# A change to a kernel

A Trainium2 kernel in raw Bass. Each change is traced through the code before it is run; then its result is given, and at the end why.

## The inputs

From the reference program:

~~~python
kernel_name = 'mk_gnn_resnorm_d4_gnn_r64_1dfcb5'
~~~

The reference program's inputs, by name, type and shape:

~~~text
x: float32 [100000, 64]
src: int32 [50000]
dst: int32 [50000]
edge_type_200: int32 [50000]
edge_weight: float32 [50000]
L0_gnn_relation_embed: float32 [200, 64]
L0_gnn_W_h: float32 [64, 256]
L0_gnn_W_t: float32 [64, 256]
L0_gnn_W_r: float32 [64, 256]
L0_gnn_att_h: float32 [4, 64]
L0_gnn_att_t: float32 [4, 64]
L0_gnn_att_r: float32 [4, 64]
L0_gnn_W_o: float32 [256, 64]
L1_gnn_W: float32 [64, 64]
L1_gnn_b: float32 [64]
L1_gnn_gamma: float32 [64]
L1_gnn_beta: float32 [64]
L2_gnn_W: float32 [3, 64, 64]
L2_gnn_bias: float32 [64]
L3_gnn_W_lin: float32 [64, 64]
L3_gnn_b_lin: float32 [64]
L3_gnn_eps: float32 [1]
L3_gnn_W1: float32 [64, 64]
L3_gnn_gamma: float32 [64]
L3_gnn_beta: float32 [64]
L3_gnn_W2: float32 [64, 64]
~~~

## The kernel

This version passes the check below. Parts that the changes do not touch are left out, as marked.

~~~python
from contextlib import ExitStack, contextmanager
import concourse.bass as bass
from concourse import mybir
P = 128
N = 100000
E = 50000
D = 64
H = 4
R = 200
BLK = 256
NBLK = 392
NP = BLK * NBLK
J = NP // P
TILES = 392
EP = TILES * P
# ... lines 16 to 75 left out
def recycle(nc):
    nc.clear_and_free_semaphores(SPENT)
    SPENT.clear()
    nc.all_engine_barrier()
# ... lines 80 to 83 left out
    def sb(name, shape, dt=F32):
        return ctx.enter_context(nc.sbuf_tensor(name, shape, dt))
# ... lines 86 to 99 left out
    t.turned = sb("turned", [Q, 3, 4, BLK])
# ... lines 101 to 126 left out
def histogram(nc, t, lo, hi):
    with ExitStack() as ctx:
        def sb(name, shape, dt=F32):
            return ctx.enter_context(nc.sbuf_tensor(name, shape, dt))
# ... lines 131 to 185 left out
        def _(pe_):
# ... lines 187 to 210 left out
            for k, source in enumerate((node[:, 0], cnt[:, 1], node[:, 1])):
                for g in range(4):
                    pe_.wait_ge(chain, 26 if k == 0 else 26 + 4 * (k - 1) + g + 1)
                    for m in range(2):
                        ins = nc.tensor.transpose(ps[0:Q, 4 + g, m * P:(m + 1) * P],
                                                  source[:, m, g * Q:(g + 1) * Q], t.ident[:])
# ... lines 217 to 231 left out
def make_keys(nc, t, key, w, lo, hi, y, flip, arrays):
    with ExitStack() as ctx:
        def sb(name, shape, dt=F32):
            return ctx.enter_context(nc.sbuf_tensor(f"mk_{name}", shape, dt))
# ... lines 236 to 249 left out
        def _(sp):
            for n, a in enumerate(arrays[0:3]):
# ... lines 252 to 284 left out
def order_keys(nc, t, key, w, y, z, flip, raw):
    with ExitStack() as ctx:
        def sb(name, shape, dt=F32):
            return ctx.enter_context(nc.sbuf_tensor(f"ok_{name}", shape, dt))
# ... lines 289 to 295 left out
        chain, turned, back = sem("chain"), sem("turned"), sem("back")
# ... lines 297 to 313 left out
        def _(dve):
# ... lines 315 to 317 left out
            def exchange(split, d, source=None):
                a, b = split(side(c.n) if source is None else source[:], d)
                if source is not None:
# ... lines 321 to 369 left out
        def _(sp):
# ... lines 371 to 376 left out
            for o in range(2):
                rows = t.ordered[o, 0:EP].rearrange("(p j) -> p j", p=P)
                after = t.ordered[o, TILES:TILES + EP].rearrange("(p j) -> p j", p=P)
                sp.dma_start(raw[:, o, 1:TILES + 1], rows).then_inc(loaded, 16)
                sp.dma_start(raw[:, o, TILES + 1:TILES + 2], after[:, 0:1], allow_slow_non_contiguous=True).then_inc(loaded, 16)
                sp.dma_start(raw[1:P, o, 0:1], rows[0:P - 1, TILES - 1:TILES], allow_slow_non_contiguous=True).then_inc(loaded, 16)
            sp.wait_ge(loaded, 96)
def read_keys(nc, t, raw):
    with ExitStack() as ctx:
# ... lines 386 to 388 left out
        chain = ctx.enter_context(semaphore(nc, "rk_chain"))
# ... lines 390 to 414 left out
        def sb(name, shape, dt=F32):
            return ctx2.enter_context(nc.sbuf_tensor(name, shape, dt))
# ... lines 417 to 429 left out
    def sb(name, shape, dt=F32):
        return ctx.enter_context(nc.sbuf_tensor(name, shape, dt))
# ... lines 432 to 464 left out
def segment_scan(nc, t, name, factor, adds, outs, reverse, biggest=False):
    C = len(adds)
# ... lines 467 to 471 left out
    with ExitStack() as ctx:
        ends = ctx.enter_context(nc.sbuf_tensor(f"{name}_ends", [P, 2, C], F32))
        across = ctx.enter_context(nc.sbuf_tensor(f"{name}_across", [C, 4, P], F32))
        into = ctx.enter_context(nc.sbuf_tensor(f"{name}_into", [P, C], F32))
        whole = ctx.enter_context(nc.sbuf_tensor(f"{name}_whole", [P, 1], F32))
        ps = ctx.enter_context(nc.psum_tensor(f"{name}_ps", [P, 3, 512], F32))
        chain = ctx.enter_context(semaphore(nc, f"{name}_chain"))
        turned = ctx.enter_context(semaphore(nc, f"{name}_turned"))
        block = ctx.enter_context(nc.Block())
        @block.vector
        def _(dve):
# ... lines 483 to 498 left out
            c.link(nc.vector.tensor_copy(into[:], ps[:, 2, 0:C]))
            for k in range(C):
                c.link(nc.vector.tensor_tensor_scan(way(outs[k]), way(factor), way(adds[k]), into[:, k:k + 1],
# ... lines 502 to 509 left out
def to_tiles(nc, t, name, rows, outs):
    F = len(rows)
    with ExitStack() as ctx:
# ... lines 513 to 515 left out
        turned = ctx.enter_context(semaphore(nc, f"{name}_turned"))
# ... lines 517 to 536 left out
def edge_fields(nc, t):
    with ExitStack() as ctx:
        def sb(name, shape, dt=F32):
            return ctx.enter_context(nc.sbuf_tensor(name, shape, dt))
# ... lines 541 to 554 left out
        with ExitStack() as c2:
            ps = c2.enter_context(nc.psum_tensor("field_ps", [P, 3, 512], F32))
            chain = c2.enter_context(semaphore(nc, "field_chain"))
# ... lines 558 to 560 left out
            turned = c2.enter_context(semaphore(nc, "firsts_turned"))
# ... lines 562 to 584 left out
            def _(dve):
# ... lines 586 to 591 left out
                for k, runs in enumerate((t.runs_s, t.runs_t)):
                    nc.vector.tensor_tensor(runs[:, 1:TILES], keys[:, k, 2:TILES + 1], keys[:, k, 1:TILES], ALU.is_equal)
                    c.link(nc.vector.memset(runs[:, 0:1], 0.0))
                for k, (last, put) in enumerate(((t.last_s, t.put_s), (last_t, t.put_t))):
# ... lines 596 to 612 left out
                for k, (span, node) in enumerate(((t.span_s, t.fix_node_s), (t.span_t, t.fix_node_t))):
                    first, after = keys[:, k, 1:2], keys[:, k, TILES + 1:TILES + 2]
# ... lines 615 to 623 left out
                    c.link(nc.vector.tensor_tensor(a, first, after, ALU.is_equal))
# ... lines 625 to 635 left out
    with ExitStack() as ctx:
        tmp = ctx.enter_context(nc.sbuf_tensor("dinv_tmp", [P, 2, TILES], F32))
        chain = ctx.enter_context(semaphore(nc, "dinv_chain"))
        root = ctx.enter_context(semaphore(nc, "dinv_root"))
# ... lines 640 to 664 left out
def weights(nc, ctx, t, w):
    def sb(name, shape, dt=F32):
        return ctx.enter_context(nc.sbuf_tensor(name, shape, dt))
# ... lines 668 to 686 left out
    with ExitStack() as c2:
# ... lines 688 to 705 left out
        def part(table, m):
            return table.rearrange("(p j) w -> p j w", p=P)[:, m * (J // XC):(m + 1) * (J // XC), :]
# ... lines 708 to 716 left out
        for h in (0, 1):
            half = slice(h * D, (h + 1) * D)
            loads.append((wo4[half], w["L0_gnn_W_o"].rearrange("(h k) d -> k h d", h=H)))
            for n, a in enumerate((w["L1_gnn_W"], w["L2_gnn_W"][0], w["L2_gnn_W"][2], w["L3_gnn_W1_T"], w["L3_gnn_W2_T"])):
                loads.append((stack[half, n, :], a))
            for n, a in enumerate((w["L1_gnn_b"], w["L2_gnn_bias"], w["L3_gnn_b_lin"])):
                loads.append((brow[0:1, n, half], a))
            for n, a in enumerate((w["L3_gnn_gamma"], w["L3_gnn_beta"])):
                loads.append((t.gb3[half, n:n + 1], a.rearrange("o d -> d o")))
            for n, a in enumerate((w["L0_gnn_att_h"], w["L0_gnn_att_t"], w["L0_gnn_att_r"])):
# ... lines 727 to 823 left out
def edge_scores(nc, t, x):
    with ExitStack() as ctx:
        def sb(name, shape, dt=F32):
            return ctx.enter_context(nc.sbuf_tensor("sc_" + name, shape, dt))
# ... lines 828 to 843 left out
        gathered, turned, xt_ready = sems("gathered"), sems("turned"), sems("xt_ready")
# ... lines 845 to 886 left out
        def _(act):
            @skewed(act, PAIRS, 1)
            def _(ago):
                for i, u in ago(1):
                    for q in range(4):
# ... lines 892 to 894 left out
                        for b, (lo, hi) in enumerate(parts):
# ... lines 896 to 899 left out
                    for b, (lo, hi) in enumerate(parts):
# ... lines 901 to 903 left out
        def _(dve):
# ... lines 905 to 908 left out
            def _(ago):
                for i, u in ago(0):
# ... lines 911 to 913 left out
                    for b, (lo, hi) in enumerate(parts):
# ... lines 915 to 927 left out
        def _(pe):
            @skewed(pe, PAIRS, 1)
            def _(ago):
# ... lines 931 to 937 left out
                for i, u in ago(1):
                    pe.wait_ge(xt_ready[u], i + 1)
                    def project(q):
# ... lines 941 to 943 left out
                        for b, (lo, hi) in enumerate(parts):
# ... lines 945 to 947 left out
                    def score(q):
# ... lines 949 to 952 left out
                        for b, (lo, hi) in enumerate(parts):
# ... lines 954 to 965 left out
                    for b, (lo, hi) in enumerate(parts):
# ... lines 967 to 970 left out
def edge_softmax(nc, t):
    with ExitStack() as ctx:
        def sb(name, shape, dt=F32):
            return ctx.enter_context(nc.sbuf_tensor("sm_" + name, shape, dt))
# ... lines 975 to 1012 left out
        with ExitStack() as c2:
            chain = c2.enter_context(semaphore(nc, "sm_chain"))
# ... lines 1015 to 1021 left out
def edge_pass(nc, t, name, kind, runs, span, fix, table=None, idx=None, put=None, target=None):
    heads = kind in ("heads", "heads_out")
    W = H * D if heads else D
    G = table.shape[1] if table is not None else 0
    O = target.shape[1]
    turned = kind in ("heads_out", "cheb2")
    C = {"heads_out": 2, "cheb2": 1}.get(kind, 0)
# ... lines 1029 to 1033 left out
    banks = kind == "heads" and table is not None
    with ExitStack() as ctx:
        def sb(n, shape, dt=F32):
            return ctx.enter_context(nc.sbuf_tensor(f"{name}_{n}", shape, dt))
# ... lines 1038 to 1051 left out
        if table is not None:
            got = sb("got", [P, RING, CT, G])
        if heads and table is not None:
# ... lines 1055 to 1092 left out
        def _(pool):
            def gather(n):
# ... lines 1095 to 1103 left out
                for c in range(CT):
                    at = bass.IndirectOffsetOnAxis(idx[:, n * CT + c:n * CT + c + 1], 0)
                    if heads:
                        pool.indirect_dma_start(out=got[:, u, c, :], out_offset=None, in_=table, in_offset=at,
                                                bounds_check=EP - 1, oob_is_err=False).then_inc(gathered[u], 16)
                    else:
                        pool.indirect_dma_start(out=got[:, u, c, :], out_offset=None, in_=table, in_offset=at
# ... lines 1111 to 1118 left out
            if table is None:
                payload_rows(nc, t, t.raw, 1, range(UNDER_HOP), t.got_t)
            if table is not None:
# ... lines 1122 to 1151 left out
        def _(dve):
# ... lines 1153 to 1156 left out
            if heads and table is not None:
# ... lines 1158 to 1161 left out
            def _(ago):
                for i, u in ago(0):
                    at = bass.ds(order(i, u) * CT, CT)
                    if table is not None:
# ... lines 1166 to 1168 left out
                    if heads:
# ... lines 1170 to 1172 left out
                        if table is None:
# ... lines 1174 to 1208 left out
                    if kind == "gin":
                        dve.wait_ge(gt_done, order(i, u) + 1)
                        wait(dve, lin_done, order(i, u) - 1)
                        for b, (lo, hi) in enumerate(parts):
# ... lines 1213 to 1252 left out
        def _(act):
            if kind == "gin":
                act.dma_start(lin[D:D + 1, :], t.b_lin).then_inc(setup, 16)
            if heads and table is not None:
# ... lines 1257 to 1260 left out
            def _(i):
                for u in range(RING):
# ... lines 1263 to 1270 left out
                    if heads and table is not None:
# ... lines 1272 to 1282 left out
                    if turned:
                        act.wait_ge(rt_done, order(i, u) + 1)
                        past(act, product, i, u, 1)
                        for m in range(C):
                            for b, (lo, hi) in enumerate(parts):
# ... lines 1288 to 1332 left out
def attention(nc, t):
    recycle(nc)
    tables = (t.edges_a, t.edges_b)
    edge_pass(nc, t, "hop0", "heads", t.runs_s, t.span_s, t.fix_edge, target=tables[0])
    for k in range(1, 4):
        recycle(nc)
        a, b = tables[(k - 1) % 2], tables[k % 2]
        edge_pass(nc, t, f"hop{k}", "heads", t.runs_s, t.span_s, t.fix_edge, table=a, idx=t.next_col, target=b)
    recycle(nc)
    edge_pass(nc, t, "hop4", "heads_out", t.runs_s, t.span_s, t.fix_node_s, table=tables[1], idx=t.next_col, put=t.put_s, target=t.sum0)
T = 14
# ... lines 1344 to 1346 left out
def chunk(table, i, u, width=D):
    return table[0:NP, :].rearrange("(p j) w -> p j w", p=P)[:, bass.ds((i * 2 + u) * T, T), 0:width]
# ... lines 1349 to 1352 left out
def dense_pass(nc, t, name, kind, src, add, weight, outs, bias=None, x1=None):
    gathered_in = kind in ("round", "join")
    with ExitStack() as ctx:
        def sb(n, shape, dt=F32):
            return ctx.enter_context(nc.sbuf_tensor(f"{name}_{n}", shape, dt))
# ... lines 1358 to 1370 left out
        if bias is not None:
            biases = 2 if kind == "join" else 1
# ... lines 1373 to 1375 left out
        banks = 1 if kind == "join" else 2
# ... lines 1377 to 1379 left out
        turned, gt_ready, product = sems("turned"), sems("gt_ready"), sems("product")
# ... lines 1381 to 1384 left out
        if kind == "join":
# ... lines 1386 to 1400 left out
        deep = {"first": 5, "cheb": 5, "round": 7, "join": 9}[kind]
        @block.sync
        def _(sp):
            @skewed(sp, STEPS, deep)
            def _(ago):
# ... lines 1406 to 1414 left out
                if kind == "join":
# ... lines 1416 to 1440 left out
        def _(pool):
# ... lines 1442 to 1446 left out
            @skewed(pool, STEPS, SHIFT if kind != "join" else JOIN + 1)
            def _(ago):
# ... lines 1449 to 1456 left out
                if gathered_in:
                    for i, u in ago(SHIFT):
                        pool.wait_ge(scaled[u], i + 1)
                        nc.gpsimd.tensor_tensor(v[:, u], v[:, u], per_feature((beta if kind == "join" else t.beta1)[:]),
# ... lines 1461 to 1467 left out
        def _(dve):
            if bias is not None:
                c = Chain(dve, bias_chain)
                if kind == "join":
# ... lines 1472 to 1475 left out
                    blocks += [(grow[:, q], t.rows[0:1, bias, q], t.gamma1[0:1], gmean[0:1, 2 + n:3 + n])
                               for n, (_, q) in enumerate(halves)]
# ... lines 1478 to 1501 left out
            @skewed(dve, STEPS, {"first": SHIFT, "cheb": NORM, "round": SHIFT, "join": JOIN}[kind])
            def _(ago):
# ... lines 1504 to 1508 left out
                if kind == "join":
# ... lines 1510 to 1528 left out
                for i, u in ago(NORM):
# ... lines 1530 to 1536 left out
                    if kind == "join":
# ... lines 1538 to 1568 left out
                if kind == "join":
# ... lines 1570 to 1581 left out
        def _(pe):
            if bias is not None:
                ins = nc.tensor.matmul(ps_t[0:3, 0, 0:P], t.ones[0:1, 0:3], t.rows[0:1, bias, :], start=True, stop=True)
                if kind == "join":
# ... lines 1586 to 1590 left out
            def _(ago):
                for i, u in ago(TURN):
# ... lines 1593 to 1596 left out
                    if kind == "join":
# ... lines 1598 to 1604 left out
                for i, u in ago(PROD):
# ... lines 1606 to 1615 left out
                    if kind == "join":
# ... lines 1617 to 1620 left out
                    if kind == "join":
# ... lines 1622 to 1624 left out
        def _(act):
            @skewed(act, STEPS, JOIN if kind == "join" else NORM)
            def _(ago):
# ... lines 1628 to 1630 left out
                if kind == "join":
# ... lines 1632 to 1634 left out
                for i, u in ago(TURN):
                    act.wait_ge(turned[u], i + 1)
                    wait(act, (g_product if kind == "join" else product)[u], i)
# ... lines 1638 to 1647 left out
                if kind == "join":
# ... lines 1649 to 1652 left out
def node_degrees(nc, t):
    with ExitStack() as c2:
# ... lines 1655 to 1657 left out
        chain = c2.enter_context(semaphore(nc, "deg_chain"))
        root = c2.enter_context(semaphore(nc, "deg_root"))
# ... lines 1660 to 1688 left out
        def sb(n, shape, dt=F32):
            return ctx.enter_context(nc.sbuf_tensor(f"bn_{n}", shape, dt))
# ... lines 1691 to 1700 left out
        loaded, g_ready, turned, gt_ready, product = sems("loaded"), sems("g_ready"), sems("turned"), sems("gt_ready"), sems("product")
# ... lines 1702 to 1779 left out
        def sb(n, shape, dt=F32):
            return ctx.enter_context(nc.sbuf_tensor(f"last_{n}", shape, dt))
# ... lines 1782 to 1873 left out
CHUNKS = TILES // T
OWN = D + 3
def round_tensors(nc, ctx, t):
    def sb(name, shape, dt=F32):
        return ctx.enter_context(nc.sbuf_tensor(name, shape, dt))
# ... lines 1879 to 1884 left out
    shared = sb("payload_or_bias_rows", [P, CHUNKS, P])
# ... lines 1886 to 1899 left out
    t.own1 = dram("own1", [NP, D + 2])
    t.xt1 = dram("xt1", [NP, D + 2])
    t.state = [None] + [dram(f"state{k}", [NP + EP + P, D]) for k in (1, 2, 3)]
# ... lines 1903 to 1905 left out
def round_weights(nc, t, w):
    with ExitStack() as ctx:
        def sb(n, shape, dt=F32):
            return ctx.enter_context(nc.sbuf_tensor("rw_" + n, shape, dt))
# ... lines 1910 to 1913 left out
        rows = sb("rows", [1, 8, D])
        split, rest = sb("split", [3, 3, D], BF16), sb("rest", [3, 3, D])
        ps = ctx.enter_context(nc.psum_tensor("rw_ps", [P, 2, 512], F32))
        blank, padded, loaded, chain, turned, spread, kept, placed = (sem(n) for n in (
            "blank", "padded", "loaded", "chain", "turned", "spread", "kept", "placed"))
        block = ctx.enter_context(nc.Block())
        @block.sync
        def _(sp):
            sp.wait_ge(blank, 1)
            for k in (1, 2, 3):
                sp.dma_start(t.state[k][NP + EP:NP + EP + P, :], t.tail[:, 0:D]).then_inc(padded, 16)
            sp.dma_start(t.x2[NP:NP + P, :], t.tail[:]).then_inc(padded, 16)
            for h in range(2):
                half = slice(h * D, (h + 1) * D)
                sp.dma_start(cols[half, 0:1], w["L1_gnn_gamma"].rearrange("o d -> d o"), allow_slow_non_contiguous=True).then_inc(loaded, 16)
                sp.dma_start(cols[half, 1:2], w["L1_gnn_beta"].rearrange("o d -> d o"), allow_slow_non_contiguous=True).then_inc(loaded, 16)
            sp.wait_ge(chain, 26)
            sp.dma_start(t.bias_scratch.rearrange("(o r) d -> o r d", o=1), rows[:, 0:6, :]).then_inc(kept, 16)
            sp.wait_ge(kept, 16)
            for k in range(3):
                for n in range(T):
                    sp.dma_start(t.bt[2 * n:2 * n + 2, k, n * D:(n + 1) * D], t.bias_scratch[2 * k:2 * k + 2, :]).then_inc(placed, 16)
            sp.wait_ge(placed, 16 * 3 * T)
            sp.wait_ge(padded, 64)
        @block.tensor
        def _(pe):
            pe.wait_ge(loaded, 64)
            nc.tensor.matmul(ps[0:1, 0, 0:D], cols[0:D, 1:2], t.dense1[0:D, 0:D], start=True, stop=True).then_inc(turned, 1)
            pe.wait_ge(chain, 26)
            for k, row in enumerate((1, 6, 7)):
                ins = nc.tensor.matmul(ps[0:3, 1, k * D:(k + 1) * D], t.ones[0:1, 0:3], rows[:, row, :], start=True, stop=True)
            ins.then_inc(spread, 1)
        @block.vector
        def _(dve):
            nc.vector.memset(t.tail[:], 0.0).then_inc(blank, 1)
            nc.vector.memset(t.bt[:], 0.0)
            nc.vector.memset(t.gw[:], 0.0)
            nc.vector.memset(t.ones3[:], 1.0)
            c = Chain(dve, chain)
            c.link(nc.vector.memset(rows[:], 0.0))
            dve.wait_ge(loaded, 64)
            c.link(nc.vector.tensor_scalar(t.dense1g[:], t.dense1[:], cols[:, 0:1], None, ALU.mult))
            dve.wait_ge(turned, 1)
            c.link(nc.vector.tensor_copy(rows[:, 2, :], ps[0:1, 0, 0:D]))
            c.link(nc.vector.tensor_copy(rows[:, 1, :], t.rows[0:1, 0, 0:D]))
            c.link(nc.vector.tensor_copy(rows[:, 3, :], t.rows[0:1, 0, 0:D]))
            c.link(nc.vector.tensor_tensor(rows[:, 6, :], rows[:, 2, :], rows[:, 3, :], ALU.add))
            halves = [(slice(h * D, (h + 1) * D), slice(h * D, (h + 1) * D)) for h in range(2)]
            made = [(t.gw[p, q], t.dense1g[p, q], t.gamma1[p], mean[p, 0:1]) for p, q in halves]
            made += [(rows[:, 4 + n, :], rows[:, 2 + n, :], t.gamma1[0:1], mean[0:1, 1 + n:2 + n]) for n in range(2)]
            for out, given, gamma, m in made:
                c.link(nc.vector.tensor_tensor(out, given, gamma, ALU.mult))
                c.link(nc.vector.tensor_reduce(m, out, AX.X, ALU.add))
                c.link(nc.vector.tensor_scalar(m, m, 1.0 / D, None, ALU.mult))
                c.link(nc.vector.tensor_scalar(out, out, m, None, ALU.subtract))
            c.link(nc.vector.tensor_tensor(rows[:, 7, :], rows[:, 4, :], rows[:, 5, :], ALU.add))
            c.link(nc.vector.tensor_reduce(mean[:, 4:5], t.beta1[:], AX.X, ALU.add))
            c.link(nc.vector.tensor_scalar(mean[:, 4:5], mean[:, 4:5], 1.0 / D, None, ALU.mult))
            c.link(nc.vector.tensor_scalar(t.beta_c[:], t.beta1[:], mean[:, 4:5], None, ALU.subtract))
            dve.wait_ge(spread, 1)
            for m in range(3):
                c.link(nc.vector.tensor_copy(rest[:, 0, :], ps[0:3, 1, m * D:(m + 1) * D]))
                for k in range(3):
                    c.link(nc.vector.tensor_copy(split[:, k, :], rest[:, k, :]))
                    if k < 2:
                        c.link(nc.vector.tensor_tensor(rest[:, k + 1, :], rest[:, k, :], split[:, k, :], ALU.subtract))
                c.link(nc.vector.tensor_scalar(rest[:, 0, :], split[:, 0, :], t.ident[0:3, 0:1], None, ALU.mult))
                for k in (1, 2):
                    c.link(nc.vector.scalar_tensor_tensor(rest[:, k, :], split[:, k, :], t.ident[0:3, k:k + 1],
# ... lines 1983 to 1995 stand in the diff
        def sem(n):
            return ctx.enter_context(semaphore(nc, f"{name}_{n}"))
        def sems(n, count=2):
            return [sem(f"{n}{u}") for u in range(count)]
        def psum(n, shape):
            return ctx.enter_context(nc.psum_tensor(f"{name}_{n}", shape, F32))
        got = sb("got", [P, 4, CT, G])
        acc = sb("acc", [P, 2, T, CW])
        mine = sb("own", [P, 2, T, OWN if first else D])
        gx = sb("gx", [P, 2, T, D])
        runs_now = sb("runs_now", [P, 2, T])
        rows_now = sb("rows_now", [2 * T, 2, P])
        if first:
# ... lines 2009 to 2015 stand in the diff
        yt = sb("yt", [P, 2, T, D + 1 if tjoin else D])
        if nps:
            y = sb("y", [P, 2, T, D + 1 if njoin else D])
        if joins:
            x1, r = (sb(n, [P, 2, T, D]) for n in ("x1", "r"))
            v, rsq = (sb(n, [P, T, D]) for n in ("v", "rsq"))
            rstat = sb("rstat", [P, 2, 4, T])
            ps_g = psum("ps_g", [P, 2, 1024])
        ps_t = psum("ps_t", [P, nb, 1024])
        ps_v = psum("ps_v", [P, nb, 1024])
        gathered, linked, copied = sems("gathered", 4), sem("linked"), sems("copied", 4)
        own_ok, runs_ready, g_ready = sems("own_ok"), sems("runs_ready"), sems("g_ready")
        own_made, q_ready, s_ready, own_used = sems("own_made"), sems("q_ready"), sems("s_ready"), sems("own_used")
        own_stored, g_stored, cols_ready, rows_ready = sems("own_stored"), sems("g_stored"), sems("cols_ready"), sems("rows_ready")
        rows_turned, cleared = sems("rows_turned"), sem("cleared")
        in0_ok, y_stored = sems("in0_ok", units), sems("y_stored", units)
        turned, gt_ready, product, sq_ready, summed = (sems(n) for n in ("turned", "gt_ready", "product", "sq_ready", "summed"))
        var_ready, root_ready, inv_ready, fac_ready = (sems(n) for n in ("var_ready", "root_ready", "inv_ready", "fac_ready"))
        y_ready = sems("y_ready", units)
        if joins:
            x1_ok, scaled, shifted, r_ready, rsq_ready, r_summed, r_var, r_root, r_inv = (sems(n, units) for n in (
                "x1_ok", "scaled", "shifted", "r_ready", "rsq_ready", "r_summed", "r_var", "r_root", "r_inv"))
        if tjoin:
            put_done = sems("put_done")
        sp_passed = sem("sp_passed")
        block = ctx.enter_context(nc.Block())
        TURN, PROD, NORM = (1, 2, 3) if nps else (0, 0, 0)
        JOIN = NORM + 2 if joins and nps else NORM
        SQUARE = JOIN - 1 if nps else JOIN
        DEEP = JOIN + 1 if nps else JOIN
        def is_t(u):
            return u % (nps + 1) == nps
        def sub(u):
            return u // (nps + 1)
        def joined(u):
            return tjoin if is_t(u) else njoin
        def order(i, u):
            return i * (units // 2) + u // 2
        def back(i, u, n):
            return i + (u - n) // units if (u - n) // units else i, (u - n) % units
        def valid(i):
            return not isinstance(i, int) or i >= 0
        def after(eng, stage, i, u):
            if valid(i):
                eng.wait_ge(stage[u % 2], order(i, u) + 1)
        def after_join(eng, stage, i, u):
            if valid(i):
                eng.wait_ge(stage[u], i + 1)
        def back_to(i, u, step, kind):
            i, u = back(i, u, step)
            while not kind(u):
                i, u = back(i, u, step)
            return i, u
        def n_back(i, u, n):
            for _ in range(n):
                i, u = back_to(i, u, 1, lambda w: not is_t(w))
            return i, u
# ... lines 2073 to 2083 stand in the diff
            return tab[base:base + EP, :].rearrange("(p j) w -> p j w", p=P)[:, columns(i, s), 0:width]
        def main_product(u):
            if not joins:
                return ps_v[:, u % 2, 0:TD]
            return ps_v[:, 0, 0:TD] if joined(u) else ps_g[:, u % 2, 0:TD]
        def tiles(flat):
            return flat.rearrange("p (t d) -> p t d", t=T)
        @block.gpsimd
        def _(pool):
            idx = t.t_row_s if first else t.comb_src
            def gather(j):
                i, s, at = j // 2, j % 2, (first_chunk + j) * T
                if first:
                    wait(pool, own_stored[s], i * 16)
                    for c in range(T):
                        pool.indirect_dma_start(out=mine[:, s, c, 0:D + 2], out_offset=None, in_=own,
                                                in_offset=bass.IndirectOffsetOnAxis(t.t_row_d[:, at + c:at + c + 1], 0)
                                                ).then_inc(own_ok[s], 16)
                for b in range(2):
                    n = 2 * s + b
                    if first:
                        wait(pool, copied[n], i)
                    else:
                        wait(pool, linked, (i * 4 + n - 3) * CT)
                    for c in range(b * CT, (b + 1) * CT):
                        pool.indirect_dma_start(out=got[:, n, c - b * CT, :], out_offset=None, in_=table,
                                                in_offset=bass.IndirectOffsetOnAxis(idx[:, at + c:at + c + 1], 0)
                                                ).then_inc(gathered[n], 16)
            def scatter(j):
                i, s, at = j // 2, j % 2, (first_chunk + j) * T
                pool.wait_ge(y_ready[s * (nps + 1) + nps], i + 1)
                for c in range(T):
                    pool.indirect_dma_start(out=t_out, out_offset=bass.IndirectOffsetOnAxis(t.put_t[:, at + c:at + c + 1], 0),
                                            in_=yt[:, s, c, :], in_offset=None, bounds_check=NP - 1,
                                            oob_is_err=False).then_inc(put_done[s], 16)
            for j in range(chunks + 1):
                if j < chunks:
                    gather(j)
                if tjoin and j > 0:
                    scatter(j - 1)
            if tjoin:
                for s in range(2):
                    pool.wait_ge(put_done[s], steps * 16 * T)
        @block.sync
        def _(sp):
            @staged(sp, steps, units, DEEP)
            def _(ago):
# ... lines 2131 to 2137 stand in the diff
                        wait(sp, g_ready[s], i)
                        sp.sem_inc(sp_passed, 1)
                        sp.dma_start(mine[:, s], edges(own, i, s, D, NP)).then_inc(own_ok[s], 16)
                for i, u in ago(TURN):
                    s = sub(u)
                    if is_t(u):
                        sp.wait_ge(g_ready[s], i + 1)
                        sp.sem_inc(sp_passed, 1)
                        sp.dma_start(edges(t.g_rows, i, s, D), gx[:, s]).then_inc(g_stored[s], 16)
                        if first:
                            sp.wait_ge(own_used[s], i + 1)
                            sp.sem_inc(sp_passed, 1)
                            sp.dma_start(edges(t.own_t, i, s, OWN), mine[:, s]).then_inc(own_stored[s], 16)
                for i, u in ago(PROD):
                    if joined(u):
                        after_join(sp, r_ready, *back_to(i, u, 2, joined))
                        sp.sem_inc(sp_passed, 1)
                        source = edges(t.own_t, i, sub(u), D) if is_t(u) else nodes(t.own1, i, u, D)
                        sp.dma_start(x1[:, slot(u)], source).then_inc(x1_ok[u], 16)
                for i, u in ago(DEEP):
                    s = sub(u)
                    if is_t(u) and not tjoin:
                        sp.wait_ge(y_ready[u], i + 1)
                        sp.sem_inc(sp_passed, 1)
                        sp.dma_start(edges(t_out, i, s, D, NP), yt[:, s]).then_inc(y_stored[u], 16)
                    elif not is_t(u):
                        sp.wait_ge(y_ready[u], i + 1)
                        sp.sem_inc(sp_passed, 1)
                        sp.dma_start(nodes(n_out, i, u, D + 1 if njoin else D), y[:, slot(u)]).then_inc(y_stored[u], 16)
            for u in range(units):
                if not (is_t(u) and tjoin):
                    sp.wait_ge(y_stored[u], steps * 16)
            for s in range(2):
                sp.wait_ge(g_stored[s], steps * 16)
                if first:
                    sp.wait_ge(own_stored[s], steps * 16)
        @block.vector
        def _(dve):
            def half(i, s, b):
                n = 2 * s + b
                dve.wait_ge(gathered[n], (i + 1) * 16 * CT)
                if b == 0:
                    dve.wait_ge(runs_ready[s], i + 1)
                    wait(dve, g_ready[s], i)
                for c in range(CT):
                    at = b * CT + c
                    before = acc[:, s, at - 1, :] if at else acc[:, 1 - s, T - 1, :]
                    if isinstance(i, int) and i == 0 and s == 0 and at == 0:
                        before = t.tail[:, 0:CW]
                    wait(dve, linked, (i * 4 + n) * CT + c)
                    nc.vector.scalar_tensor_tensor(acc[:, s, at, :], before, runs_now[:, s, at:at + 1], got[:, n, c, 0:CW],
                                                   ALU.mult, ALU.add).then_inc(linked, 1)
                if first:
                    nc.vector.tensor_copy(t.comb_src[:, bass.ds((first_chunk + i * 2 + s) * T + b * CT, CT)],
                                          got[:, n, :, D + 1]).then_inc(copied[n], 1)
            def finish(i, u):
                s = sub(u)
                at = columns(i, s)
                dve.wait_ge(own_ok[s], (i + 1) * 16 * (T if first else 1))
                wait(dve, g_stored[s], i * 16)
                after(dve, turned, i - 1, u)
                dve.wait_ge(linked, (i * 4 + 2 * s + 2) * CT)
                if first:
                    dis = mine[:, s, :, D]
                    wait(dve, rows_ready[s], i)
                    nc.vector.scalar_tensor_tensor(gx[:, s], mine[:, s, :, 0:D], 1.0, per_node(dis), ALU.mult,
                                                   ALU.mult).then_inc(own_made[s], 1)
                    nc.vector.reciprocal(q[:, s], dis).then_inc(q_ready[s], 1)
                    nc.vector.tensor_copy(t.dis_t[:, at], dis)
# ... lines 2207 to 2217 left out
            def y_free(i, u):
                if is_t(u) and tjoin:
                    wait(dve, put_done[sub(u)], i * 16 * T)
# ... lines 2221 to 2226 left out
            def result(i, u):
                return yt[:, sub(u)] if is_t(u) else y[:, slot(u)]
            if first_chunk == 0:
                nc.vector.memset(t.tail[:], 0.0).then_inc(cleared, 1)
                dve.wait_ge(cleared, 1)
            def variance(i, u):
                k = u % 2
                after(dve, sq_ready, i, u)
                nc.vector.tensor_reduce(stat[:, k, 0, :], sq[:, k], AX.X, ALU.add).then_inc(summed[k], 1)
                after(dve, summed, i, u)
                if is_t(u):
                    nc.vector.scalar_tensor_tensor(stat[:, k, 1, :], stat[:, k, 0, :], 1.0 / D, t.epsdeg_t[:, columns(i, sub(u))],
# ... lines 2239 to 2241 left out
            def norm(i, u):
                k, s = u % 2, sub(u)
                after(dve, root_ready, i, u)
                nc.vector.reciprocal(stat[:, k, 3, :], stat[:, k, 2, :]).then_inc(inv_ready[k], 1)
                after(dve, inv_ready, i, u)
# ... lines 2247 to 2268 left out
            def r_norm(i, u):
                if joined(u):
# ... lines 2271 to 2275 left out
                    dinv = t.dinv_t[:, columns(i, sub(u))] if is_t(u) else t.dinv[:, bass.ds(n_chunk(i, u) * T, T)]
# ... lines 2277 to 2279 left out
            def front(i, u):
                if is_t(u):
                    if nps == 0:
                        half(i, sub(u), 0)
                    half(i, sub(u), 1)
                    finish(i, u)
                elif is_t(u + 1):
                    half(i, sub(u), 0)
            @staged(dve, steps, units, JOIN)
            def _(ago):
                order_of_work = ((NORM, variance), (JOIN, r_variance), (0, front), (NORM, norm), (JOIN, r_norm))
                if nps == 0:
# ... lines 2292 to 2295 left out
            dve.wait_ge(linked, chunks * T)
            nc.vector.tensor_copy(t.tail[:, 0:CW], acc[:, 1, T - 1, :])
        @block.tensor
        def _(pe):
            @staged(pe, steps, units, PROD)
            def _(ago):
                for i, u in ago(TURN):
                    k, s = u % 2, sub(u)
# ... lines 2304 to 2309 left out
                    after(pe, gt_ready, *back(i, u, nb))
# ... lines 2311 to 2318 left out
                for i, u in ago(PROD):
                    k, s = u % 2, sub(u)
                    after(pe, gt_ready, i, u)
                    if is_t(u):
                        pe.wait_ge(rows_ready[s], i + 1)
                    plain = first if is_t(u) else n_in is t.own1
                    outs = [(main_product(u), t.dense1 if plain else t.dense1g, 0 if plain else 1)]
                    if joined(u):
                        outs.append((ps_g[:, k, 0:TD], t.gw, 2))
                        after(pe, sq_ready, *back_to(i, u, 1, joined))
# ... lines 2329 to 2346 left out
        def _(act):
            def fetch(i, s):
                base = (first_chunk + i * 2 + s) * T
# ... lines 2350 to 2354 left out
            def refetch(i, u):
                if is_t(u):
                    fetch(i + 1, sub(u))
            def root(i, u):
                k = u % 2
                after(act, var_ready, i, u)
# ... lines 2361 to 2365 left out
            def take_turned(i, u):
                k = u % 2
                after(act, turned, i, u)
                after(act, product, *back(i, u, 2))
                if is_t(u):
                    kept = t.rows_t[:, bass.ds(first_chunk + i * 2 + sub(u), 1), :].rearrange("k o p -> k (o p)")
                    if first:
                        act.wait_ge(rows_turned[sub(u)], i + 1)
                        nc.scalar.copy(kept, ps_t[0:2 * T, u % nb, TD:TD + P])
                        kept = ps_t[0:2 * T, u % nb, TD:TD + P]
                    nc.scalar.copy(rows_now[:, sub(u)], kept).then_inc(rows_ready[sub(u)], 1)
                nc.scalar.copy(gt[:, k], ps_t[:, u % nb, 0:TD]).then_inc(gt_ready[k], 1)
            def square(i, u):
                k = u % 2
                after(act, product, i, u)
                after(act, summed, *back(i, u, 2))
# ... lines 2382 to 2389 left out
            def _(ago):
                order_of_work = ((TURN, refetch), (NORM, root), (JOIN, root_r), (TURN, take_turned), (PROD, square), (SQUARE, square_r))
                if nps == 0:
# ... lines 2393 to 2396 left out
def fix_pass(nc, t, name, kind, t_out):
    first, join = kind == "first", kind == "join"
    W = D + 1 if first else D
    which = {"first": 0, "mid": 1, "join": 1}[kind]
    with ExitStack() as ctx:
        def sb(n, shape, dt=F32):
            return ctx.enter_context(nc.sbuf_tensor(f"{name}_{n}", shape, dt))
# ... lines 2404 to 2410 left out
        y = sb("y", [P, D + 1 if join else D])
        ps = ctx.enter_context(nc.psum_tensor(f"{name}_ps", [P, 5, 512], F32))
        got, chain, into, turned, copied, rows_turned, rows_ok, product, squared, root, done = (sem(n) for n in (
            "got", "chain", "into", "turned", "copied", "rows_turned", "rows_ok", "product", "squared", "root", "done"))
        block = ctx.enter_context(nc.Block())
        links = {"first": 7, "mid": 1, "join": 1}[kind]
        @block.gpsimd
        def _(pool):
# ... lines 2419 to 2423 left out
            pool.wait_ge(chain, links + (10 if join else 6))
            rows = t.fix_node_t if join else t.fix_into
            pool.indirect_dma_start(out=t_out, out_offset=bass.IndirectOffsetOnAxis(rows[:, 0:1], 0), in_=y[:], in_offset=None
# ... lines 2427 to 2429 left out
        def _(pe):
            nc.tensor.matmul(ps[:, 0, 0:W], t.span_t[:], t.tail[:, 0:W], start=True, stop=True).then_inc(into, 1)
# ... lines 2432 to 2438 left out
                pe.wait_ge(rows_ok, 1)
            wts = t.dense1 if first else t.dense1g
            nc.tensor.matmul(ps[:, 3, 0:D], t.fix_rows[:], t.bt[0:2, which, 0:D], start=True, stop=False, skip_group_check=True)
            ins = nc.tensor.matmul(ps[:, 3, 0:D], gt[:], wts[0:D, 0:D], start=False, stop=True, skip_group_check=True)
            if join:
                nc.tensor.matmul(ps[:, 4, 0:D], t.fix_rows[:], t.bt[0:2, 2, 0:D], start=True, stop=False, skip_group_check=True)
                ins = nc.tensor.matmul(ps[:, 4, 0:D], gt[:], t.gw[0:D, 0:D], start=False, stop=True, skip_group_check=True)
            ins.then_inc(product, 1)
        @block.scalar
        def _(act):
            act.wait_ge(turned, 1)
            nc.scalar.copy(gt[:], ps[0:D, 2, 0:P]).then_inc(copied, 1)
            if first:
                act.wait_ge(rows_turned, 1)
                nc.scalar.copy(t.fix_rows[:], ps[0:2, 1, 0:P]).then_inc(rows_ok, 1)
            act.wait_ge(product, 1)
            nc.scalar.activation(sq[:], ps[:, 3, 0:D], ACT.Square).then_inc(squared, 1)
            act.wait_ge(chain, links + 2)
            nc.scalar.activation(stat[:, 2:3], stat[:, 1:2], ACT.Sqrt).then_inc(root, 1)
            if join:
                act.wait_ge(chain, links + 6)
                nc.scalar.activation(sq[:], v[:], ACT.Square).then_inc(squared, 1)
                act.wait_ge(chain, links + 8)
                nc.scalar.activation(stat[:, 6:7], stat[:, 5:6], ACT.Sqrt).then_inc(root, 1)
        @block.vector
        def _(dve):
            c = Chain(dve, chain)
            dve.wait_ge(into, 1)
            dve.wait_ge(got, 32 if first else 16)
            if first:
                dis = t.fix_own[:, D:D + 1]
                c.link(nc.vector.tensor_copy(stat[:, 0:1], t.fix_edge_t[:]))
                c.link(nc.vector.tensor_scalar(t.fix_into[:], stat[:, 0:1], float(NP), None, ALU.add))
                c.link(nc.vector.reciprocal(t.fix_q[:, 1:2], dis))
                c.link(nc.vector.tensor_tensor(t.fix_q[:, 0:1], t.fix_own[:, D + 2:D + 3], ps[:, 0, D:D + 1], ALU.add))
                c.link(nc.vector.tensor_tensor(t.fix_eps[:], t.fix_q[:, 1:2], t.fix_q[:, 1:2], ALU.mult))
                c.link(nc.vector.tensor_scalar(t.fix_eps[:], t.fix_eps[:], EPS, None, ALU.mult))
            c.link(nc.vector.tensor_tensor(g[:], g[:], ps[:, 0, 0:D], ALU.add))
            dve.wait_ge(squared, 1)
            c.link(nc.vector.tensor_reduce(stat[:, 0:1], sq[:], AX.X, ALU.add))
            c.link(nc.vector.scalar_tensor_tensor(stat[:, 1:2], stat[:, 0:1], 1.0 / D, t.fix_eps[:], ALU.mult, ALU.add))
            dve.wait_ge(root, 1)
            c.link(nc.vector.reciprocal(stat[:, 3:4], stat[:, 2:3]))
            if not join:
                c.link(nc.vector.tensor_tensor(stat[:, 3:4], stat[:, 3:4], t.fix_own[:, D:D + 1], ALU.mult))
                c.link(nc.vector.tensor_copy(v[:], ps[:, 3, 0:D]))
                c.link(nc.vector.tensor_scalar(y[:], v[:], stat[:, 3:4], None, ALU.mult))
            else:
                c.link(nc.vector.tensor_scalar(v[:], ps[:, 4, 0:D], stat[:, 3:4], None, ALU.mult))
                c.link(nc.vector.tensor_tensor(v[:], v[:], t.beta_c[:], ALU.add))
                c.link(nc.vector.tensor_tensor(v[:], v[:], t.fix_own[:, 0:D], ALU.add))
                dve.wait_ge(squared, 2)
                c.link(nc.vector.tensor_reduce(stat[:, 4:5], sq[:], AX.X, ALU.add))
                c.link(nc.vector.tensor_scalar(stat[:, 5:6], stat[:, 4:5], 1.0 / D, EPS, ALU.mult, ALU.add))
                dve.wait_ge(root, 2)
                c.link(nc.vector.reciprocal(stat[:, 7:8], stat[:, 6:7]))
                nc.vector.tensor_copy(y[:, D:D + 1], t.fix_own[:, D + 1:D + 2])
                c.link(nc.vector.tensor_scalar(y[:, 0:D], v[:], stat[:, 7:8], None, ALU.mult))
def target_rows(nc, t):
    with ExitStack() as ctx:
        mask, part_of = (ctx.enter_context(nc.sbuf_tensor(f"tr_{n}", [P, 2, TILES], F32)) for n in ("choice", "choice_parts"))
        source = ctx.enter_context(nc.sbuf_tensor("tr_source", [P, TILES], F32))
        chain = ctx.enter_context(semaphore(nc, "tr_chain"))
        block = ctx.enter_context(nc.Block())
        @block.vector
        def _(dve):
            c = Chain(dve, chain)
            choose(nc, c, t, 1, t.raw, 1, ((0, source[:]),), mask, part_of)
            nc.vector.tensor_copy(t.t_row_s[:, 0:TILES], source[:])
def gcn_rounds(nc, t):
    recycle(nc)
# ... lines 2510 to 2523 stand in the diff
    fix_pass(nc, t, "fix4", "join", t.x2)
def node_tensors(nc, ctx, t):
    def sb(name, shape, dt=F32):
        return ctx.enter_context(nc.sbuf_tensor(name, shape, dt))
    def dram(name, shape, dt=F32):
        return nc.dram_tensor(name, shape, dt).ap()
    t.dis = sb("dis", [P, J])
    t.dinv = sb("dinv", [P, J])
    t.real = sb("real", [P, J])
    t.bn = sb("bn", [P, 2])
    t.x2 = dram("x2", [NP + P, D + 1])
    t.x3 = dram("x3", [NP, D])
    t.z1t = dram("z1t", [2 * STEPS, P, TD])
def four_layers(nc, w, out):
    SPENT.clear()
    with ExitStack() as ctx:
        t = tensors(nc, ctx)
        add_tensors(nc, ctx, t)
        node_tensors(nc, ctx, t)
        round_tensors(nc, ctx, t)
        constants(nc, t)
        sort_edges(nc, ctx, t, w)
        round_weights(nc, t, w)
        edge_fields(nc, t)
        edge_scores(nc, t, w["x"])
        edge_softmax(nc, t)
        attention(nc, t)
        recycle(nc)
        node_degrees(nc, t)
        dense_pass(nc, t, "first", "first", w["x"], t.sum0, t.dense0, [t.own1, t.xt1])
        gcn_rounds(nc, t)
        recycle(nc)
        edge_pass(nc, t, "cheb1", "cheb1", t.runs_s, t.span_s, t.fix_edge, table=t.x2, idx=t.t_col, target=t.cheb_rows)
        recycle(nc)
        edge_pass(nc, t, "cheb2", "cheb2", t.runs_s, t.span_s, t.fix_node_s, table=t.cheb_rows, idx=t.next_col, put=t.put_s, target=t.sum_s)
        recycle(nc)
        dense_pass(nc, t, "chebd", "cheb", t.x2, t.sum_s, t.dense2, [t.x3], bias=1)
        recycle(nc)
        edge_pass(nc, t, "gin", "gin", t.runs_s, t.span_s, t.fix_node_s, table=t.x3, idx=t.t_col, put=t.put_s, target=t.sum_s)
        recycle(nc)
        gin_first(nc, t, t.x3, t.sum_s, t.z1t)
        gin_last(nc, t, t.x3, t.z1t, out)
def kernel(**inputs):
    import numpy as np
    import concourse.bacc as bacc
    from concourse.bass_utils import run_bass_kernel_spmd
    a = {k: np.asarray(v) for k, v in inputs.items()}
    def halves(v, pad):
        out = np.full(EP, pad, v.dtype)
        out[:E] = v
        return np.ascontiguousarray(out.reshape(2, P, HCOL).transpose(1, 0, 2).reshape(P, TILES))
    x = np.zeros((NP, D), a["x"].dtype)
    x[:N] = a["x"]
    arrays = {"x": x, "src": halves(a["src"], N), "dst": halves(a["dst"], N),
              "etype": halves(a["edge_type_200"], 0), "weight": halves(a["edge_weight"], 0)}
    for k, v in a.items():
        if k.startswith("L"):
            if k in ("L3_gnn_W_lin", "L3_gnn_W1", "L3_gnn_W2"):
                arrays[k + "_T"] = np.ascontiguousarray(v.T)
            else:
                arrays[k] = np.ascontiguousarray(v.reshape(1, -1) if v.ndim == 1 else v)
    nc = bacc.Bacc("TRN2", target_bir_lowering=False, num_devices=1)
    w = {}
    for name, v in arrays.items():
        w[name] = nc.dram_tensor(f"in_{name}", v.shape, mybir.dt.from_np(v.dtype), kind="ExternalInput").ap()
    out = nc.dram_tensor("out", [NP, D], F32, kind="ExternalOutput").ap()
    four_layers(nc, w, out)
    r = run_bass_kernel_spmd(nc, [{f"in_{name}": v for name, v in arrays.items()}], core_ids=[0])
    return r.results[0]["out"][:N]
~~~

## The check

Each version is built for the chip and then run in the instruction-level simulator with its race detector on. The run must end, and the outputs must be finite and agree with the reference within bounds. A version can fail by a data race, a semaphore race, a deadlock, NaN or inf, wrong values, a read of memory that it has not written, or a refusal by the build. The simulator fills memory that was never written with NaN and refuses most reads of bytes that still belong to an earlier tile. The race detector takes semaphore waits and drains, with what follows from them, as order. Queue order serves between TensorE's matmuls and transposes, except in the row-tile case below; on another engine it does not order a compute instruction's write after an earlier compute instruction's read, whatever the distance. It also counts as data races, when nothing orders them, two engines on one PSUM bank and 32-partition quadrant, reads included; two matmuls from different row tiles of one tiling mode into one bank and quadrant; and two Pool instructions in which different Q7 cores both read or both write the same 16 partitions, the cores being counted from each operand's start partition. A wait on an engine's compute instruction covers its earlier compute instructions. Most reads of SBUF or PSUM bytes last written under another tensor's name are refused, padding included.

## Change 1, to the kernel above

~~~diff
--- before.py
+++ after.py
@@ -1983,13 +1983,14 @@
                                                           rest[:, k - 1, :], ALU.mult, ALU.add))
                 c.link(nc.vector.tensor_copy(t.brow[:, m, :].rearrange("k (t d) -> k t d", t=T),
                                              rest[:, 2, :].unsqueeze(1).to_broadcast([3, T, D])))
-def round_pass(nc, t, name, first_chunk, chunks, tkind, table, own, nps, nkind, n_in, n_out, t_out):
+def round_pass(nc, t, name, first_chunk, chunks, tkind, table, own, nps, nkind, n_in, n_out, t_out, first_node=0):
     steps, units = chunks // 2, 2 * (nps + 1)
     first, tjoin, njoin = tkind == "first", tkind == "join", nps > 0 and nkind == "join"
     joins = tjoin or njoin
     G = D + 2 if first else D
     CW = D + 1 if first else D
     nb = 1 if joins else 2
+    ahead = 2 if nps == 1 else 4
     with ExitStack() as ctx:
         def sb(n, shape, dt=F32):
             return ctx.enter_context(nc.sbuf_tensor(f"{name}_{n}", shape, dt))
@@ -2009,7 +2010,7 @@
             q = sb("q", [P, 2, T])
             sq_cols = sb("sq_cols", [P, 2, T, 2])
         if nps:
-            in0 = sb("in0", [P, 4, T, D])
+            in0 = sb("in0", [P, ahead, T, D])
         gt = sb("gt", [P, 2, TD])
         sq = sb("sq", [P, 2, T, D])
         stat = sb("stat", [P, 2, 4, T])
@@ -2073,11 +2074,13 @@
         def columns(i, s):
             return bass.ds((first_chunk + i * 2 + s) * T, T)
         def n_chunk(i, u):
-            return (i * 2 + sub(u)) * nps + u % (nps + 1)
+            return (i * 2 + sub(u)) * nps + u % (nps + 1) + first_node
         def slot(u):
+            if nps == 1:
+                return sub(u)
             return u % (nps + 1) % 2 if nps else u % 2
         def n_slot(u):
-            return (sub(u) * nps + u % (nps + 1)) % 4
+            return (sub(u) * nps + u % (nps + 1)) % ahead
         def nodes(tab, i, u, width):
             return tab[0:NP, :].rearrange("(p j) w -> p j w", p=P)[:, bass.ds(n_chunk(i, u) * T, T), 0:width]
         def edges(tab, i, s, width, base=0):
@@ -2131,7 +2134,7 @@
                 for i, u in ago(0):
                     s = sub(u)
                     if not is_t(u):
-                        after(sp, turned, *n_back(i, u, 4))
+                        after(sp, turned, *n_back(i, u, ahead))
                         sp.sem_inc(sp_passed, 1)
                         sp.dma_start(in0[:, n_slot(u)], nodes(n_in, i, u, D)).then_inc(in0_ok[u], 16)
                     elif not first:
@@ -2510,14 +2513,16 @@
     target_rows(nc, t)
     round_pass(nc, t, "r1a", 0, CHUNKS // 2, "first", t.xt1, t.own1, 4, "step", t.own1, t.state[1], t.state[1])
     recycle(nc)
-    round_pass(nc, t, "r1b", CHUNKS // 2, CHUNKS // 2, "first", t.xt1, t.own1, 4, "step", t.state[1], t.state[2], t.state[1])
+    round_pass(nc, t, "r1b", CHUNKS // 2, CHUNKS // 4, "first", t.xt1, t.own1, 8, "step", t.state[1], t.state[2], t.state[1])
+    recycle(nc)
+    round_pass(nc, t, "r1c", 3 * CHUNKS // 4, CHUNKS // 4, "first", t.xt1, t.own1, 8, "step", t.state[2], t.state[3], t.state[1])
     recycle(nc)
     fix_pass(nc, t, "fix1", "first", t.state[1])
     recycle(nc)
-    round_pass(nc, t, "r2", 0, CHUNKS, "mid", t.state[1], t.state[1], 2, "step", t.state[2], t.state[3], t.state[2])
+    round_pass(nc, t, "r2", 0, CHUNKS, "mid", t.state[1], t.state[1], 1, "join", t.state[3], t.x2, t.state[2])
     fix_pass(nc, t, "fix2", "mid", t.state[2])
     recycle(nc)
-    round_pass(nc, t, "r3", 0, CHUNKS, "mid", t.state[2], t.state[2], 2, "join", t.state[3], t.x2, t.state[3])
+    round_pass(nc, t, "r3", 0, CHUNKS, "mid", t.state[2], t.state[2], 1, "join", t.state[3], t.x2, t.state[3], CHUNKS)
     fix_pass(nc, t, "fix3", "mid", t.state[3])
     recycle(nc)
     round_pass(nc, t, "r4", 0, CHUNKS, "join", t.state[3], t.state[3], 0, "step", None, None, t.x2)
~~~

### Trace

1. The hunks in order.
 - Signature: `first_node=0` is added, and `ahead = 2 if nps == 1 else 4` is set.
 - `in0` becomes `[P, ahead, T, D]`.
 - `n_chunk` adds `first_node`. `slot` returns `sub(u)` for nps 1. `n_slot` is taken modulo `ahead`.
 - The sync queue's wait on `turned` before a load of `in0` goes `ahead` node units back instead of 4.
 - Calls: r1b gets `CHUNKS // 4` chunks and nps 8. A new r1c starts at `3 * CHUNKS // 4` with the same sizes. r2 and r3 become nps 1 with "join" nodes reading `t.state[3]`. r3 passes `CHUNKS` as `first_node`.

2. Constants. `TILES` is 392 and `T` is 14, so `CHUNKS = TILES // T` is 28. `NP` is 256 * 392 = 100352, so `J` is 784 and there are 784 / 14 = 56 node chunks. `CHUNKS // 2` is 14, `CHUNKS // 4` is 7 and `3 * CHUNKS // 4` is 21.

3. `in0` ring for nps 1. Node units are u = 0 and 2, and `n_slot` gives sub(u) % 2 = 0, 1. Is a slot reloaded before its reader is done? `n_back(i, u, 2)` from (1, 0) steps to (0, 2) and then (0, 0), the same slot 0. The wait is `turned[0] >= order(0, 0) + 1 = 1`, which the tensor engine raises after reading that slot. For (1, 2) it goes back to (0, 2), slot 1, `order` 1, so the wait is 2. The ring closes on `after(sp, turned, *n_back(i, u, ahead))`.

4. `in0` ring for nps 8. `ahead` stays 4. Node units 0..7 give slots 0..3, 0..3; units 9..16 give (8 + 0..7) % 4, the same again. Four node units back is always the same slot: from u = 9, back over 7, 6, 5 to u = 5? The walk skips t unit 8 and takes 7, 6, 5, 4. Correcting: the fourth is u = 4, slot 0, which matches u = 9's slot 0. This holds.

5. Parity of shared stages with nps 8. `units` is 2 * 9 = 18, `units // 2` is 9, and u = 0..17 holds nine even and nine odd numbers. `order(0, 16)` is 8 and `order(1, 0)` is 9, so the two-way semaphores stay consecutive. `slot(u)` is u % 9 % 2: u = 7 gives 1 and u = 9 gives 0, but u = 6 also used slot 0, and the next after u = 9 is u = 10 with slot 1. Alternation across the t unit is kept, as 8 is even.

6. Semaphores for units 18. `in0_ok`, `y_stored` and `y_ready` take 54. The remaining printed lists for a pass without joins come to about 53. That is near 107, against the 256 that the Trainium skill gives per NeuronCore, and a `recycle` stands on each side of r1b and r1c. No refusal is seen there.

7. Edge chunks of r1b. `steps, units = chunks // 2, 2 * (nps + 1)`: chunks is 7, which is odd, so steps is 3. The staged loops are given `steps`, and each step handles `s` = 0 and 1, so they cover edge chunks 0..5 of the pass and never chunk 6. Question: does any wait or count still use `chunks` itself?

8. The Pool queue does. `for j in range(chunks + 1)` with `if j < chunks: gather(j)` issues j = 0..6. At j = 6, i is 3 and s is 0. `wait(pool, own_stored[s], i * 16)` asks for 48, and sync stores `own_t` once per step for s = 0, so three stores give 48. The `copied[0]` and `copied[1]` waits ask for 3, and the vector engine gives three of each. So the seventh gather is issued and ends; nothing consumes it. Its writes to `mine[:, 0]` and `got` follow the earlier readers by those waits as far as printed.

9. The vector queue does too. After the staged work stands `dve.wait_ge(linked, chunks * T)`, here 7 * 14 = 98. The only increment of `linked` is in `half`: `ALU.mult, ALU.add).then_inc(linked, 1)`, once per c. `front` calls `half(i, sub(u), 0)` where `is_t(u + 1)`, that is u = 7 and 16, and `half(i, sub(u), 1)` at u = 8 and 17. The halves of one chunk cover T = 14 columns, so a step adds 2 * 14 = 28.
 - Trip 0 ends with 28, trip 1 with 56, and trip 2, the last, with 84.
 - For comparison r1a has chunks 14, steps 7: 7 * 28 = 196 = 14 * 14, so its wait is met.
 In r1b the value stops at 84 and the vector engine waits for 98 for ever.

10. Can something else supply the missing 14? `linked` is made fresh in the pass by `sem("linked")`, and no printed gpsimd, sync, tensor or scalar line increments it. The body of `staged` is left out, but it receives `steps` = 3, and the sync lines `sp.wait_ge(y_stored[u], steps * 16)` count exactly that many trips, so a fourth trip is not intended by them. The wait therefore stays unmet; the block never ends and the `recycle` barrier after it is not reached.

11. Node coverage in the same pass. `n_chunk` reaches (2 * 2 + 1) * 8 + 7 = 47, so chunks 48..55 of `t.state[2]` would not be written, and r1c would leave the same gap in `t.state[3]`. Those unwritten reads lie in later passes, behind the hang.

12. r2 and r3, briefly. nps 1, steps 14, units 4: `n_chunk` spans 0..27 and, with `first_node` 28, 28..55, so `x2` rows are covered. With joins, the node unit has k = 0 and writes `ps_v[:, 0]` and `ps_g[:, 0]`, while the t unit has k = 1 and writes `ps_g[:, 1]`. `slot(u)` alternates 0, 1 over node units. No earlier fault comes from here.

13. Weighing. The node gap of step 11 is real but met only later. The unmet wait of step 9 is certain on every schedule, in the first changed call. r1a keeps its sizes and should run through. The forecast is a hang in r1b, with the vector engine on `linked >= 98` while the semaphore stands at 84.

Verdict before the run: it deadlocks (chance of passing: 2 in 100).

### Result

The version deadlocked.

~~~text
DeadlockException: Deadlock detected!
simulate(): machine quiescent with 6 timeline(s) still parked — deadlock:
  The program has branches, so an instruction said to be still to come may never run.
  Core 0: DVE is stuck at I-23349 (TensorCopy, kernel.py:2300): r1b_linked (Sem158) is 84 and must be >= 98. Everything found on this core that adds to it has run; DVE I-23293 (TensorScalarPtr, kernel.py:2191) is the last in program order.
  Core 0: PL is stuck at I-24936 (EventSemaphore, just before kernel.py:77): barrier_Pool_Activation_PE_DVE_SP_gather (Sem96) is 3 and must be >= 4. DVE I-24931 (Drain, just after kernel.py:2300) would add 1, but comes 2 instructions after I-23349, where DVE is stuck; 96 more instructions would add to it.
  Core 0: PE is stuck at I-24930 (EventSemaphore, just after kernel.py:2346): barrier_Pool_Activation_PE_DVE_SP_release (Sem97) is 0 and must be >= 1. PL I-24937 (EventSemaphore, just before kernel.py:77) would add 4, but comes 1 instruction after I-24936, where PL is stuck; 24 more instructions would add to it.
  Core 0: ACT is stuck at I-24928 (EventSemaphore, just after kernel.py:2364): barrier_Pool_Activation_PE_DVE_SP_release (Sem97) is 0 and must be >= 1. PL I-24937 (EventSemaphore, just before kernel.py:77) would add 4, but comes 1 instruction after I-24936, where PL is stuck; 24 more instructions would add to it.
  ... the rest is left out
~~~

## Trying a fix

Step 9 found it: `r1b_linked` is 84 of `chunks * T` = 98 because 7 chunks give 3 steps. r1c repeats the slip. Even counts must total 28 edge chunks while each table gets all 56 node chunks, step 11's gap; six passes of 8 or 4 supply both.

~~~diff
--- before.py
+++ after.py
@@ -2512,10 +2512,12 @@
     recycle(nc)
     target_rows(nc, t)
-    round_pass(nc, t, "r1a", 0, CHUNKS // 2, "first", t.xt1, t.own1, 4, "step", t.own1, t.state[1], t.state[1])
-    recycle(nc)
-    round_pass(nc, t, "r1b", CHUNKS // 2, CHUNKS // 4, "first", t.xt1, t.own1, 8, "step", t.state[1], t.state[2], t.state[1])
-    recycle(nc)
-    round_pass(nc, t, "r1c", 3 * CHUNKS // 4, CHUNKS // 4, "first", t.xt1, t.own1, 8, "step", t.state[2], t.state[3], t.state[1])
-    recycle(nc)
+    start = 0
+    for name, chunks, nps, k, first_node in (("r1a", 8, 4, 1, 0), ("r1b", 4, 6, 1, 32), ("r1c", 4, 8, 2, 0),
+                                             ("r1d", 4, 6, 2, 32), ("r1e", 4, 8, 3, 0), ("r1f", 4, 6, 3, 32)):
+        n_in = t.own1 if k == 1 else t.state[k - 1]
+        round_pass(nc, t, name, start, chunks, "first", t.xt1, t.own1, nps, "step", n_in, t.state[k], t.state[1], first_node)
+        recycle(nc)
+        start += chunks
+    assert start == CHUNKS
     fix_pass(nc, t, "fix1", "first", t.state[1])
     recycle(nc)
~~~

Every pass now has an even chunk count, so `linked` reaches `chunks * T`: 112 or 56. Edge chunks run 0 to 27 in order with `t.tail` carried; nodes split 32 + 24 per table. All `nps` stay even and at most 8, so rings and semaphore totals hold. The risks are two-step passes through the unseen `staged`, and r2 or r3 with four units, a depth of 6 and unprinted waits, which the hang hid. Chance of passing: 72 in 100.

The patched version passed the check.

The pass confirms that the six even passes end and agree with the reference; the patched version was not run on a chip. The patch cures the fault. It gives up 14 chunks in r1a and three calls for six, with more `recycle` barriers. Two phrases of the forecast fit the six calls alone: r2 and r3 pass nps 1, and their `linked` reaches 28 * 14 = 392. `round_pass` still accepts an odd `chunks`.

## Why change 1 failed

The rule comes from the code: a wait needs increments that reach its value, so a pass whose steps each take two edge chunks needs an even number of chunks. Before the change `CHUNKS // 2` protected the closing wait on `linked`, being 14 in both calls of the first round. A chip would hang too: no instruction supplies the missing increments (not run).

The trace in hindsight. Step 9 decided it, with step 7 supplying the odd count. Step 8 is borne out in that Pool reached the barrier. Step 10 relied on the left-out body of `staged`; the message settles it, since no further adder was found. Step 11's second fault is likely real but was never reached (not run); the patched version does not have it, as 4 * 8 and 8 * 4 give 32 node chunks and 4 * 6 gives the other 24. Steps 4 to 6 concern nps 8, which r1c and r1e of the patched version use over two steps, and they pass. Steps 3 and 12 are borne out too: the patched version leaves the r2 and r3 calls, `ahead` and `slot` as they are.

To carry over. When a change splits a pass into smaller calls, compute every halved trip count with the new number and compare it with each wait or loop that still uses the unhalved one; in this pass an odd count leaves both a wait unmet and work undone.
